# A change to a kernel

A Trainium2 kernel in Tile for eight cores. Each change is traced through the code before it is run; then its result is given, and at the end why.

## The inputs

From the reference program:

~~~python
kernel_name = 'mk_conv_preact_d2_conv_nchw256_r2_c597e8'
~~~

The reference program's inputs, by name, type and shape, before any split over the cores:

~~~text
x: bfloat16 [4, 128, 112, 112]
L0_conv_ln_gamma: bfloat16 [128]
L0_conv_ln_beta: bfloat16 [128]
L0_conv_w_qkv: bfloat16 [384, 128]
L0_conv_b_qkv: bfloat16 [384]
L0_conv_w_out: bfloat16 [128, 128]
L0_conv_b_out: bfloat16 [128]
L1_conv_Wqkv: bfloat16 [128, 384]
L1_conv_bqkv: bfloat16 [384]
L1_conv_dw_w: bfloat16 [128, 1, 3, 3]
L1_conv_dw_b: bfloat16 [128]
L1_conv_Wproj: bfloat16 [128, 128]
L1_conv_bproj: bfloat16 [128]
L1_conv_bn1_g: bfloat16 [128]
L1_conv_bn1_b: bfloat16 [128]
L1_conv_bn1_m: bfloat16 [128]
L1_conv_bn1_v: bfloat16 [128]
L1_conv_alpha1: bfloat16 [1]
L1_conv_Wfc1: bfloat16 [128, 1024]
L1_conv_bfc1: bfloat16 [1024]
L1_conv_Wfc2: bfloat16 [1024, 128]
L1_conv_bfc2: bfloat16 [128]
L1_conv_bn2_g: bfloat16 [128]
L1_conv_bn2_b: bfloat16 [128]
L1_conv_bn2_m: bfloat16 [128]
L1_conv_bn2_v: bfloat16 [128]
L1_conv_alpha2: bfloat16 [1]
~~~

## The kernel

This version passes the check below.

~~~python
from concourse import bass, mybir
from concourse.libnrt import PhysicalAddress, get_dma_mask_from_physical, logical_to_physical_core_id
from concourse.kernels.custom_comms.operand import DstId, remote_transfer
from concourse.masks import make_identity
F32 = mybir.dt.float32
BF = mybir.dt.bfloat16
ALU = mybir.AluOpType
AF = mybir.ActivationFunctionType
NT = 6272
WR = 896
def input_shard_spec():
    return {"x": (("core_a", "core_b"), None, "hbm", None)}
def chip_phys(arm):
    lg0 = arm.logical - arm.logical % 8
    return [logical_to_physical_core_id(lg, arm.node_id_4 & 1, trn_type="TRN2") for lg in range(lg0, lg0 + 8)]
def kernel(tc, ins, outs):
    nc = tc.nc
    x, out = ins["x"], outs[0]
    lpc = nc.allow_low_precision(reason="bf16 storage, fp32 accumulation")
    lpc.__enter__()
    V, A, P_, T = nc.vector, nc.scalar, nc.gpsimd, nc.tensor
    def mm(o, l, r, start=True, stop=True, tp=None):
        if tp is None:
            T.matmul(o, l, r, start=start, stop=stop)
        else:
            T.matmul(o, l, r, start=start, stop=stop, tile_position=tp)
    def exchange(dst, src):
        with tc.collective(replica_groups=[list(range(8))], shared_outs=[dst], sems=1) as cc:
            (recv,) = cc.sems
            inc = cc.remote_dma_broadcast_einops(dst, src, remote_sem=recv, repeat="R p f -> S p R f")
            cc.wait_inc(recv, inc, acquire=[dst])
    pid = V.partition_id()
    half = pid % 2
    pbase = (pid // 2) * 2
    pid_pe = T.partition_id()
    pbase_pe = (pid_pe // 2) * 2
    itop = nc.s_assert_within(8 + half * (pid - 9), 0, 8)
    ibot = nc.s_assert_within(pid + 1 + half * (7 - pid), 0, 8)
    with tc.sbuf_pool(name="const", bufs=1) as cp:
        rows = cp.tile([23, 128], BF, name="rows")
        rows0 = cp.tile([5, 128], BF, name="rows0")
        wpr = cp.tile([128, 128], BF, name="wpr")
        x1 = cp.tile([128, NT], BF, name="x1")
        t1 = cp.tile([128, NT], BF, name="t1")
        wq = cp.tile([128, 3, 128], BF, name="wq")
        wo = cp.tile([128, 128], BF, name="wo")
        W1 = cp.tile([128, 384], BF, name="W1")
        Wf1 = cp.tile([128, 1024], BF, name="Wf1")
        Wf2 = cp.tile([128, 8, 128], BF, name="Wf2")
        WP = cp.tile([128, 4, 128], BF, name="WP")
        dwb = cp.tile([128, 32, 9], BF, name="dwb")
        al = cp.tile([128, 2], BF, name="al")
        brow = cp.tile([128, 256], BF, name="brow")
        ident = cp.tile([128, 128], BF, name="ident")
        ones = cp.tile([128, 128], BF, name="ones")
        onesm = cp.tile([128, 1], BF, name="onesm")
        bones = cp.tile([128, 128], F32, name="bones")
        m01 = cp.tile([128, 2], F32, name="m01")
        ind = cp.tile([128, 2], BF, name="ind")
        mask16 = cp.tile([128, 32], F32, name="mask16")
        sm = cp.tile([128, 32], F32, name="sm")
        sm0 = cp.tile([128, 5], F32, name="sm0")
        epsc = cp.tile([128, 1], F32, name="epsc")
        negC = cp.tile([128, 1], F32, name="negC")
        WqT = cp.tile([128, 384], BF, name="WqT")
        Wc = cp.tile([128, 384], BF, name="Wc")
        woT = cp.tile([128, 128], BF, name="woT")
        svec = cp.tile([128, 16], F32, name="svec")
        smb = cp.tile([128, 8], BF, name="smb")
        st1 = cp.tile([128, 2], F32, name="st1")
        e1 = cp.tile([128, 8, 2], F32, name="e1")
        st2 = cp.tile([128, 2], F32, name="st2")
        e2 = cp.tile([128, 8, 2], F32, name="e2")
        bst = cp.tile([128, 14, 6], F32, name="bst")
        bst2 = cp.tile([128, 14, 6], F32, name="bst2")
        vecs = [("L0_conv_ln_gamma", 1), ("L0_conv_ln_beta", 1), ("L0_conv_b_qkv", 3), ("L0_conv_b_out", 1),
                ("L1_conv_bqkv", 3), ("L1_conv_dw_b", 1), ("L1_conv_bproj", 1), ("L1_conv_bn1_g", 1),
                ("L1_conv_bn1_b", 1), ("L1_conv_bn1_m", 1), ("L1_conv_bn1_v", 1), ("L1_conv_bfc1", 8),
                ("L1_conv_bfc2", 1), ("L1_conv_bn2_g", 1), ("L1_conv_bn2_b", 1), ("L1_conv_bn2_m", 1),
                ("L1_conv_bn2_v", 1)]
        col = {}
        off = 0
        for n, k in vecs:
            col[n] = off
            off += k
        def C(n, k=0):
            n = ("L0_conv_" if n in ("ln_gamma", "ln_beta", "b_qkv", "b_out") else "L1_conv_") + n
            return (sm0 if col[n] < 5 else sm)[:, col[n] + k:col[n] + k + 1]
        with tc.sbuf_pool(name="l0", bufs=1) as lp, tc.psum_pool(name="ps0", bufs=1) as pp:
            xs = lp.tile([128, NT], BF, name="xs")
            xf = x.rearrange("b c h w -> (b c) (h w)")
            make_identity(nc, ident[:])
            A.dma_start(out=wq[:], in_=ins["L0_conv_w_qkv"].rearrange("(j p) c -> p j c", p=128))
            for i, (n, k) in enumerate(vecs[:3]):
                A.dma_start(out=rows0[col[n]:col[n] + k, :], in_=ins[n].rearrange("(k p) -> k p", k=k))
            A.preload_act_table_set("natural_log_exp_and_others")
            for k in range(7):
                nc.sync.dma_start(out=xs[:, k * WR:(k + 1) * WR], in_=xf[:, k * WR:(k + 1) * WR])
            nc.sync.dma_start(out=rows[0:1, :], in_=ins["L0_conv_b_out"].rearrange("(k p) -> k p", k=1))
            nc.sync.dma_start(out=wo[:], in_=ins["L0_conv_w_out"][:, :])
            for i, (n, k) in enumerate(vecs):
                if i >= 4:
                    nc.sync.dma_start(out=rows[col[n] - 5:col[n] - 5 + k, :], in_=ins[n].rearrange("(k p) -> k p", k=k))
            nc.sync.dma_start(out=W1[:], in_=ins["L1_conv_Wqkv"][:, :])
            nc.sync.dma_start(out=al[:, 0:1], in_=ins["L1_conv_alpha1"].rearrange("(o a) -> o a", o=1).to_broadcast([128, 1]))
            nc.sync.dma_start(out=al[:, 1:2], in_=ins["L1_conv_alpha2"].rearrange("(o a) -> o a", o=1).to_broadcast([128, 1]))
            nc.sync.dma_start(out=brow[:], in_=ins["L1_conv_bqkv"].rearrange("(o n) -> o n", o=1)[:, 128:384].to_broadcast([128, 256]))
            nc.sync.dma_start(out=wpr[:], in_=ins["L1_conv_Wproj"][:, :])
            nc.sync.dma_start(out=Wf1[:], in_=ins["L1_conv_Wfc1"][:, :])
            nc.sync.dma_start(out=Wf2[:], in_=ins["L1_conv_Wfc2"].rearrange("(m p) o -> p m o", p=128))
            for s in range(4):
                nc.sync.dma_start(out=WP[32 * s:32 * s + 32], in_=ins["L1_conv_Wproj"].rearrange("(i e) o -> e i o", e=32))
                nc.sync.dma_start(out=dwb[32 * s:32 * s + 32].rearrange("p e t -> p (e t)"),
                                  in_=ins["L1_conv_dw_w"][32 * s:32 * s + 32].rearrange("e o a b -> o (e a b)").to_broadcast([32, 288]))
            NV = 2
            Vb = [lp.tile([128, 14, 4, 32], BF, name=f"Vb{i}") for i in range(NV)]
            idf = lp.tile([128, 128], F32, name="idf")
            cent = lp.tile([128, 128], F32, name="cent")
            P_.tensor_copy(idf[:], ident[:])
            P_.tensor_scalar(cent[:], ident[:], -1.0 / 128, None, op0=ALU.add)
            for i in range(NV):
                P_.memset(Vb[i][:], 0.0)
            V.memset(onesm[:], 1.0 / 128)
            V.memset(epsc[:], 1e-5)
            V.memset(negC[:], 0.0)
            V.memset(ind[:], 0.0)
            V.memset(ind[0:64, 0:1], 1.0)
            V.memset(ind[64:128, 1:2], 1.0)
            def masks():
                V.memset(ones[:], 1.0)
                b4 = lp.tile([128, 32], F32, name="b4")
                V.reduce_sum(b4[:], idf[:].rearrange("p (g k) -> p g k", k=4), axis=mybir.AxisListType.X)
                b16 = lp.tile([128, 8], F32, name="b16")
                V.reduce_sum(b16[:], idf[:].rearrange("p (g k) -> p g k", k=16), axis=mybir.AxisListType.X)
                V.tensor_scalar(b4[:], b4[:], 0.125, None, op0=ALU.mult)
                V.reduce_sum(m01[:], b16[:].rearrange("p (j t) -> p t j", t=2), axis=mybir.AxisListType.X)
                V.tensor_copy(bones[:].rearrange("p (g k) -> p g k", k=4), b4[:].rearrange("p (g o) -> p g o", o=1).to_broadcast([128, 32, 4]))
                V.tensor_scalar(mask16[:].rearrange("p (t k) -> p t k", t=2), m01[:].rearrange("p (t o) -> p t o", o=1).to_broadcast([128, 2, 16]), 0.25, None, op0=ALU.mult)
            def pa(nm="a"):
                return pp.tile([128, 512], F32, name=nm, tag="a", bufs=4)
            ps = pa()
            mm(ps[:, 0:5], rows0[:], ident[0:5, 0:5])
            A.activation(sm0[:], ps[:, 0:5], AF.Copy)
            ps = pa()
            for j in range(3):
                mm(ps[:, 128 * j:128 * j + 128], wq[:, j, :], ident[:])
            Wg = lp.tile([128, 384], F32, name="Wg")
            A.activation(Wg[:], ps[:, 0:384], AF.Copy, scale=C("ln_gamma"))
            A.activation(WqT[:], ps[:, 0:384], AF.Copy)
            ps = pa()
            mm(ps[:, 0:384], cent[:], Wg[:])
            A.activation(Wc[:, 0:128], ps[:, 0:128], AF.Copy, scale=0.25)
            A.activation(Wc[:, 128:256], ps[:, 128:256], AF.Copy)
            WvP = lp.tile([128, 2, 4, 16], BF, name="WvP")
            A.activation(WvP[:].rearrange("c p j d -> c j p d"), ps[:, 256:384].rearrange("c (j p d) -> c j p d", j=4, p=2), AF.Copy)
            P_.tensor_copy(smb[:, 0:1], C("ln_beta"))
            psq = pa()
            mm(psq[:, 0:1], WqT[:, 0:128], smb[:, 0:1])
            mm(psq[:, 1:2], WqT[:, 256:384], smb[:, 0:1])
            APC = [5, 8, 11]
            DPC = [i for i in range(14) if i not in APC]
            NA, ND = len(APC), len(DPC)
            asum = lp.tile([128, 2, NA], F32, name="asum")
            junk = lp.tile([128, 2 * NA, 448], BF, name="junk")
            for n, i in enumerate(DPC):
                V.bn_stats(bst[:, n, :], xs[:, 448 * i:448 * i + 448])
            for n, i in enumerate(APC):
                sl = slice(448 * i, 448 * i + 448)
                A.activation(junk[:, 2 * n, :], xs[:, sl], AF.Identity, accum_out=asum[:, 0, n:n + 1])
                A.activation(junk[:, 2 * n + 1, :], xs[:, sl], AF.Square, accum_out=asum[:, 1, n:n + 1])
            mv1 = lp.tile([128, 6], F32, name="mv1")
            V.bn_aggr(mv1[:, 0:2], bst[:, 0:ND, :])
            V.reduce_sum(mv1[:, 4:6], asum[:], axis=mybir.AxisListType.X)
            V.scalar_tensor_tensor(mv1[:, 1:2], mv1[:, 0:1], mv1[:, 0:1], mv1[:, 1:2], op0=ALU.mult, op1=ALU.add)
            V.tensor_scalar(mv1[:, 2:4], mv1[:, 0:2], ND / 14.0, None, op0=ALU.mult)
            V.scalar_tensor_tensor(st1[:], mv1[:, 4:6], 1.0 / NT, mv1[:, 2:4], op0=ALU.mult, op1=ALU.add)
            masks()
            bq = svec[:, 0:1]
            V.tensor_scalar(bq, psq[:, 0:1], C("b_qkv", 0), 0.25, op0=ALU.add, op1=ALU.mult)
            V.tensor_scalar(smb[:, 1:2], psq[:, 1:2], C("b_qkv", 2), None, op0=ALU.add)
            def warm(n, r):
                ps = pa()
                for _ in range(n):
                    mm(ps[:, 0:448], ident[:], r)
            warm(5, junk[:, 2 * NA - 1, :])
            bo = svec[:, 1:2]
            a1, a2, x1a, x1b, c2 = (svec[:, 6:7], svec[:, 7:8], svec[:, 8:9], svec[:, 9:10], svec[:, 10:11])
            bq1, bk1 = svec[:, 11:12], svec[:, 12:13]
            cs = cp.tile([128, 8], F32, name="cs")
            alf = lp.tile([128, 2], F32, name="alf")
            def late_prep():
                ps = pa()
                mm(ps[:, 0:23], rows[:], ident[0:23, 0:23])
                V.tensor_copy(sm[:, 5:28], ps[:, 0:23])
                ps = pa()
                mm(ps[:, 0:128], wo[:], ident[:])
                A.activation(woT[:], ps[:, 0:128], AF.Copy)
                ps = pa()
                mm(ps[:, 0:1], woT[:], smb[:, 1:2])
                V.tensor_scalar(bo, ps[:, 0:1], C("b_out"), None, op0=ALU.add)
            def l1_prep(stage):
                if stage == 0:
                    P_.tensor_copy(alf[:], al[:])
                    P_.tensor_copy(smb[:, 3:4], C("dw_b"))
                    for n, bn in enumerate(("bn1", "bn2")):
                        P_.tensor_copy(cs[:, n:n + 1], C(bn + "_v"))
                    A.activation(cs[:, 0:2], cs[:, 0:2], AF.Ln, bias=epsc[:])
                elif stage == 1:
                    A.activation(cs[:, 0:2], cs[:, 0:2], AF.Exp, scale=-0.5)
                    for n, (bn, a_) in enumerate((("bn1", a1), ("bn2", a2))):
                        P_.tensor_tensor(cs[:, 2:3], cs[:, n:n + 1], C(bn + "_g"), op=ALU.mult)
                        P_.tensor_tensor(a_, cs[:, 2:3], alf[:, n:n + 1], op=ALU.add)
                        P_.tensor_tensor(cs[:, 3:4], cs[:, 2:3], C(bn + "_m"), op=ALU.mult)
                        P_.tensor_tensor(cs[:, 4 + n:5 + n], C(bn + "_b"), cs[:, 3:4], op=ALU.subtract)
                else:
                    ps = pa()
                    mm(ps[:, 0:1], wpr[:], smb[:, 3:4])
                    V.tensor_tensor(cs[:, 7:8], ps[:, 0:1], C("bproj"), op=ALU.add)
                    V.scalar_tensor_tensor(c2, C("bfc2"), a2, cs[:, 5:6], op0=ALU.mult, op1=ALU.add)
            def gn_scale(e, s_ap, nb_ap, tag):
                w = lp.tile([128, 8], F32, name="gnw" + tag)
                p = pa()
                for i in range(2):
                    mm(p[:, 0:2], bones[:], e[:, bass.ds(pbase_pe + i, 1), :].rearrange("p a f -> p (a f)"), start=(i == 0), stop=(i == 1))
                V.tensor_copy(w[:, 2:4], p[:, 0:2])
                V.scalar_tensor_tensor(w[:, 4:5], w[:, 2:3], w[:, 2:3], w[:, 3:4], op0=ALU.mult, op1=ALU.subtract)
                V.tensor_scalar(w[:, 4:5], w[:, 4:5], -1.0, 0.0, op0=ALU.mult, op1=ALU.max)
                A.activation(w[:, 5:6], w[:, 4:5], AF.Ln, bias=epsc[:])
                A.activation(s_ap, w[:, 5:6], AF.Exp, scale=-0.5)
                V.scalar_tensor_tensor(nb_ap, w[:, 2:3], -1.0, s_ap, op0=ALU.mult, op1=ALU.mult)
            def stats_out(bs, st, tag):
                mv = lp.tile([128, 2], F32, name="mv" + tag)
                V.bn_aggr(mv[:], bs[:])
                V.tensor_copy(st[:, 0:1], mv[:, 0:1])
                V.scalar_tensor_tensor(st[:, 1:2], mv[:, 0:1], mv[:, 0:1], mv[:, 1:2], op0=ALU.mult, op1=ALU.add)
            exchange(e1[:], st1[:])
            s1, o1 = svec[:, 2:3], svec[:, 3:4]
            gn_scale(e1, s1, o1, "1")
            st = [dict() for _ in range(7)]
            GR = [(0, 8), (8, 6)]
            def tl(k, nm, shape, bufs, dt=BF):
                st[k][nm] = lp.tile(shape, dt, name=nm, tag=nm, bufs=bufs)
                return st[k][nm]
            def A1(k):
                g = tl(k, "g", [128, WR], 3)
                sq = tl(k, "sq", [128, WR], 2)
                (V if k < 1 else P_).tensor_scalar(g[:], xs[:, k * WR:(k + 1) * WR], s1, o1, op0=ALU.mult, op1=ALU.add)
                (V if k < 1 else P_).tensor_tensor(sq[:], g[:], g[:], op=ALU.mult)
            def A2(k):
                g, sq = st[k]["g"], st[k]["sq"]
                ps = pa()
                for c in range(7):
                    mm(ps[:, c:c + 1], g[:, 128 * c:128 * c + 128], onesm[:])
                for c in range(7):
                    mm(ps[:, 8 + c:9 + c], sq[:, 128 * c:128 * c + 128], onesm[:])
                ln = tl(k, "ln", [128, 3, 16], 2, F32)
                A.activation(ln[:, 0, :].rearrange("p (a b) -> p a b", a=2)[:, :, 0:7],
                             ps[:, 0:16].rearrange("p (a b) -> p a b", a=2)[:, :, 0:7], AF.Copy)
                E = V if k == 0 else P_
                E.tensor_tensor(ln[:, 1, 0:7], ln[:, 0, 0:7], ln[:, 0, 0:7], op=ALU.mult)
                E.tensor_tensor(ln[:, 1, 0:7], ln[:, 0, 8:15], ln[:, 1, 0:7], op=ALU.subtract)
                E.tensor_scalar(ln[:, 1, 0:7], ln[:, 1, 0:7], 0.0, None, op0=ALU.max)
            def A2b(k):
                ln = st[k]["ln"]
                rs = tl(k, "rs", [128, 8], 2)
                A.activation(ln[:, 2, 0:7], ln[:, 1, 0:7], AF.Ln, bias=epsc[:])
                A.activation(rs[:, 0:7], ln[:, 2, 0:7], AF.Exp, scale=-0.5)
            def spread(ps, lo, col):
                t = lo
                while t < lo + 448:
                    c = t // 128
                    e = min(lo + 448, 128 * c + 128)
                    mm(ps[:, t - lo:e - lo], col(c), ident[:, t - 128 * c:e - 128 * c])
                    t = e
            def A3(k):
                g, rs = st[k]["g"], st[k]["rs"]
                xn = tl(k, "xn", [128, WR], 2)
                xnv = xn[:].rearrange("p (w r c) -> p r w c", r=8, c=8)
                for hh in range(2):
                    ps = pa()
                    lo = 448 * hh
                    spread(ps, lo, lambda c: rs[:, c:c + 1].to_broadcast([128, 128]))
                    V.tensor_tensor(xnv[:, 4 * hh:4 * hh + 4], g[:, lo:lo + 448].rearrange("p (r w c) -> p r w c", r=4, c=8),
                                    ps[:, 0:448].rearrange("p (r w c) -> p r w c", r=4, c=8), op=ALU.mult)
            def KK(k, hh):
                w0, nw = GR[hh]
                lo, n = 64 * w0, 64 * nw
                xn = st[k]["xn"]
                if hh == 0:
                    tl(k, "Q", [128, WR], 2)
                    tl(k, "Km", [128, 14, 2, 64], 2)
                Km = st[k]["Km"]
                ps = pa()
                mm(ps[:, 0:n], Wc[:, 128:256], xn[:, lo:lo + n])
                ks = lp.tile([128, 512], BF, name="ks", tag="ks", bufs=2)
                A.activation(ks[:, 0:n], ps[:, 0:n], AF.Copy)
                kv = ks[:, 0:n].rearrange("p (w t) -> p w t", t=64)
                V.tensor_scalar(Km[:, w0:w0 + nw, 0, :], kv, m01[:, 0:1], None, op0=ALU.mult)
                V.tensor_scalar(Km[:, w0:w0 + nw, 1, :], kv, m01[:, 1:2], None, op0=ALU.mult)
            def QQ(k, hh):
                w0, nw = GR[hh]
                lo, n = 64 * w0, 64 * nw
                xn, Q = st[k]["xn"], st[k]["Q"]
                ps = pa()
                mm(ps[:, 0:n], Wc[:, 0:128], xn[:, lo:lo + n])
                A.activation(Q[:, lo:lo + n], ps[:, 0:n], AF.Identity, bias=bq)
            def VV(k, hh):
                w0, nw = GR[hh]
                lo, n = 64 * w0, 64 * nw
                xn = st[k]["xn"]
                vb = Vb[k % NV]
                ps = pa()
                for w in range(nw):
                    for p in range(2):
                        mm(ps[64 * p:64 * p + 64, 64 * w:64 * w + 64], xn[:, lo + 64 * w:lo + 64 * w + 64],
                           WvP[:, p].rearrange("c j d -> c (j d)"), tp=(0, 64 * p))
                vc = lp.tile([128, 512], BF, name="vc", tag="vc", bufs=2)
                V.tensor_copy(vc[:, 0:n], ps[:, 0:n])
                vcv = vc[:, 0:n].rearrange("p (w j d) -> p w j d", j=4, d=16)
                P_.tensor_copy(vb[0:64, w0:w0 + nw, :, 0:16], vcv[0:64])
                P_.tensor_copy(vb[64:128, w0:w0 + nw, :, 16:32], vcv[64:128])
            def SS(k, hh, jj):
                w0, nw = GR[hh]
                Q, Km = st[k]["Q"], st[k]["Km"]
                sp = st[k]["sp%d%d" % (hh, jj)] = pp.tile([128, 2, 512], F32, name="s", tag="s", bufs=2)
                for w in range(nw):
                    for j2 in range(2):
                        j = 2 * jj + j2
                        mm(sp[:, j2, 64 * w:64 * w + 64], Km[32 * j:32 * j + 32, w0 + w].rearrange("p a t -> p (a t)"),
                           Q[32 * j:32 * j + 32, 64 * (w0 + w):64 * (w0 + w) + 64], tp=(32 * j, 0))
            def EE(k, hh, jj):
                n = 64 * GR[hh][1]
                if jj == 0:
                    st[k]["P%d" % hh] = lp.tile([128, 4, n], BF, name="P%d" % hh, tag="P%d" % hh, bufs=2)
                Ph, sp = st[k]["P%d" % hh], st[k]["sp%d%d" % (hh, jj)]
                A.activation(Ph[:, 2 * jj:2 * jj + 2, :], sp[:, :, 0:n], AF.Exp, bias=negC[:])
            def PV(k, hh):
                w0, nw = GR[hh]
                lo, n = 64 * w0, 64 * nw
                Ph, vb = st[k]["P%d" % hh], Vb[k % NV]
                if hh == 0:
                    tl(k, "osb", [128, WR], 2)
                po = pa()
                for w in range(nw):
                    for j in range(4):
                        mm(po[32 * j:32 * j + 32, 64 * w:64 * w + 64], vb[:, w0 + w, j, :], Ph[:, j, 64 * w:64 * w + 64], tp=(0, 32 * j))
                A.activation(st[k]["osb"][:, lo:lo + n], po[:, 0:n], AF.Copy)
            def ZZ(k):
                zp = pa()
                for hh in range(2):
                    w0, nw = GR[hh]
                    Ph = st[k]["P%d" % hh]
                    for pr in range(nw // 2):
                        for j in range(4):
                            c = 8 * (w0 // 2 + pr) + 2 * j
                            mm(zp[:, c:c + 2], Ph[:, j, 128 * pr:128 * pr + 128], ind[:])
                rz = tl(k, "rz", [128, 56], 2)
                V.reciprocal(rz[:], zp[:, 0:56])
                rzx = tl(k, "rzx", [128, 7, 128], 2)
                (V if k == 6 else P_).tensor_copy(rzx[:].rearrange("p a (h d) -> p (a h) d", d=16), rz[:].rearrange("p (h o) -> p h o", o=1).to_broadcast([128, 56, 16]))
            def NO(k):
                rzx, o_sb = st[k]["rzx"], st[k]["osb"]
                on = tl(k, "on", [128, WR], 2)
                for hh in range(2):
                    lo = 448 * hh
                    ps = pa()
                    spread(ps, lo, lambda c: rzx[:, c, :])
                    V.tensor_tensor(on[:, lo:lo + 448], o_sb[:, lo:lo + 448], ps[:, 0:448], op=ALU.mult)
            def PR(k, hh):
                onv = st[k]["on"][:].rearrange("p (w r c) -> p r w c", r=8, c=8)
                for _ in range(1):
                    lo = k * WR + 448 * hh
                    ps = pa()
                    mm(ps[:, 0:448], woT[:], onv[:, 4 * hh:4 * hh + 4])
                    V.scalar_tensor_tensor(x1[:, lo:lo + 448], ps[:, 0:448], bo, xs[:, lo:lo + 448], op0=ALU.add, op1=ALU.add)
                    V.bn_stats(bst2[:, 2 * k + hh, :], x1[:, lo:lo + 448])
            def do(f, k, *a):
                if 0 <= k < 7:
                    f(k, *a)
            msch = tc.manual_schedule(engines={mybir.EngineType.PE, mybir.EngineType.Activation, mybir.EngineType.DVE})
            for t in range(-3, 7):
                if t == 1:
                    msch.__enter__()
                if t == 0:
                    SS(0, 0, 0)
                do(SS, t, 0, 1)
                do(EE, t, 0, 0)
                do(A1, t + 3)
                do(KK, t + 1, 0)
                do(PV, t - 1, 1)
                do(A2, t + 2)
                do(PR, t - 2, 0)
                do(SS, t, 1, 0)
                do(EE, t, 0, 1)
                do(QQ, t + 1, 0)
                do(ZZ, t - 1)
                do(VV, t + 1, 0)
                do(PR, t - 2, 1)
                if t == -2:
                    warm(3, st[0]["sq"][:, 0:448])
                do(SS, t, 1, 1)
                do(EE, t, 1, 0)
                do(KK, t + 1, 1)
                do(PV, t, 0)
                do(NO, t - 1)
                do(A2b, t + 2)
                if t in (2, 3, 4):
                    l1_prep(t - 2)
                if t >= 0:
                    do(SS, t + 1, 0, 0)
                do(EE, t, 1, 1)
                do(A3, t + 2)
                do(QQ, t + 1, 1)
                do(VV, t + 1, 1)
                if t == -3:
                    late_prep()
            PV(6, 1)
            ZZ(6)
            PR(5, 0)
            PR(5, 1)
            NO(6)
            PR(6, 0)
            PR(6, 1)
            msch.__exit__(None, None, None)
            stats_out(bst2, st2, "2")
            exchange(e2[:], st2[:])
            s2, o2 = svec[:, 4:5], svec[:, 5:6]
            gn_scale(e2, s2, o2, "2")
        l1ctx = tc.sbuf_pool(name="l1", bufs=1)
        lp = l1ctx.__enter__()
        with tc.psum_pool(name="ps1", bufs=1) as pp:
            W1s = lp.tile([128, 384], BF, name="W1s")
            V.tensor_scalar(W1s[:], W1[:], s2, None, op0=ALU.mult)
            V.tensor_copy(smb[:, 2:3], o2)
            V.tensor_scalar(smb[:, 4:5], st2[:, 0:1], float(NT), None, op0=ALU.mult)
            ps = pp.tile([128, 512], F32, name="k", tag="m", bufs=1)
            mm(ps[:, 384:385], W1[:, 0:128], smb[:, 2:3])
            mm(ps[:, 385:386], W1[:, 128:256], smb[:, 2:3])
            mm(ps[:, 0:256], smb[:, 2:3].to_broadcast([128, 128]), W1[:, 128:384])
            mm(ps[:, 256:384], smb[:, 4:5].to_broadcast([128, 128]), W1s[:, 256:384])
            V.tensor_tensor(bq1, ps[:, 384:385], C("bqkv", 0), op=ALU.add)
            nbk = lp.tile([128, 128], BF, name="nbk")
            bvr = lp.tile([128, 128], F32, name="bvr")
            svr = lp.tile([128, 128], F32, name="svr")
            V.scalar_tensor_tensor(nbk[:], ps[:, 0:128], -1.0, brow[:, 0:128], op0=ALU.mult, op1=ALU.subtract)
            V.tensor_tensor(smb[:, 5:6], ps[:, 385:386], C("bqkv", 1), op=ALU.add)
            gl = lp.tile([128, 1], BF, name="gl")
            A.activation(gl[:], s2, AF.Gelu)
            def l1_late():
                V.tensor_copy(bk1, smb[:, 5:6])
                V.tensor_tensor(bvr[:], ps[:, 128:256], brow[:, 128:256], op=ALU.add)
                V.tensor_copy(svr[:], ps[:, 256:384])
                V.tensor_tensor(cs[:, 6:7], cs[:, 7:8], o2, op=ALU.add)
                V.scalar_tensor_tensor(x1b, cs[:, 6:7], a1, cs[:, 4:5], op0=ALU.mult, op1=ALU.add)
                V.tensor_tensor(x1a, a1, s2, op=ALU.mult)
            qp = lp.tile([128, 58, 114], BF, name="qp")
            P_.memset(qp[:, :, 0:1], 0.0)
            P_.memset(qp[:, :, 113:114], 0.0)
            pay = lp.tile([128, 256], BF, name="pay")
            e3 = lp.tile([128, 9, 256], BF, name="e3")
            P_.memset(e3[:, 8, :], 0.0)
            pctx = pp.tile([128, 132], F32, name="ctx", tag="ctx", bufs=1)
            vvt = [lp.tile([128, 4, 130], BF, name=f"vv{i}") for i in range(3)]
            for i in range(3):
                P_.memset(vvt[i][:, :, 128:130], 1.0)
            def qproj(t):
                ps = pp.tile([128, 512], F32, name="q", tag="q", bufs=2)
                mm(ps[:, 0:448], W1s[:, 0:128], x1[:, 448 * t:448 * t + 448])
                dst = qp[:, 1 + 4 * t:5 + 4 * t, 1:113]
                src = ps[:, 0:448].rearrange("p (r c) -> p r c", c=112)
                if t % 3 == 2:
                    V.tensor_scalar(dst, src, bq1, 0.0, op0=ALU.add, op1=ALU.max)
                else:
                    A.activation(dst, src, AF.Relu, bias=bq1)
            qproj(0)
            qproj(13)
            P_.tensor_copy(pay[:, 32:144], qp[:, 1, 1:113])
            P_.tensor_copy(pay[:, 144:256], qp[:, 56, 1:113])
            for gidx in range(13):
                cks = list(range(4 * gidx, min(49, 4 * gidx + 4)))
                n = len(cks)
                pk = pp.tile([128, 4, 128], F32, name="pk", tag="pk", bufs=2)
                pv = pp.tile([128, 4, 128], F32, name="pv", tag="pv", bufs=2)
                for i, c in enumerate(cks):
                    mm(pk[:, i, :], x1[:, 128 * c:128 * c + 128], W1s[:, 128:256])
                    mm(pv[:, i, :], x1[:, 128 * c:128 * c + 128], W1s[:, 256:384])
                kk = lp.tile([128, 4, 128], BF, name="kk", tag="kk", bufs=3)
                vv = vvt[gidx % 3]
                V.tensor_tensor(kk[:, 0:n, :], pk[:, 0:n, :], nbk[:].rearrange("p (o d) -> p o d", o=1).to_broadcast([128, n, 128]), op=ALU.max)
                A.activation(vv[:, 0:n, 0:128], pv[:, 0:n, :], AF.Copy)
                for i, c in enumerate(cks):
                    mm(pctx[:, 0:129], kk[:, i, :], vv[:, i, 0:129], start=(c == 0), stop=(c == 48))
            l1_late()
            cw = lp.tile([128, 130], F32, name="cw")
            V.scalar_tensor_tensor(cw[:, 128:129], bk1, float(NT), pctx[:, 128:129], op0=ALU.mult, op1=ALU.add)
            V.scalar_tensor_tensor(cw[:, 0:128], svr[:], bk1, pctx[:, 0:128], op0=ALU.mult, op1=ALU.add)
            V.scalar_tensor_tensor(cw[:, 0:128], bvr[:], cw[:, 128:129], cw[:, 0:128], op0=ALU.mult, op1=ALU.add)
            for i in range(4):
                sl = slice(32 * i, 32 * i + 32)
                V.tensor_tensor(pay[sl, 0:32], cw[sl, sl], mask16[sl, :], op=ALU.mult)
            exchange(e3[:, 0:8, :], pay[:])
            for t in range(1, 13):
                qproj(t)
            V.tensor_copy(qp[:, 0, 1:113], e3[:, bass.ds(itop, 1), 144:256].rearrange("p a n -> p (a n)"))
            V.tensor_copy(qp[:, 57, 1:113], e3[:, bass.ds(ibot, 1), 32:144].rearrange("p a n -> p (a n)"))
            cx = lp.tile([128, 32], F32, name="cx")
            V.tensor_tensor(cx[:], e3[:, bass.ds(pbase, 1), 0:32].rearrange("p a n -> p (a n)"),
                            e3[:, bass.ds(pbase + 1, 1), 0:32].rearrange("p a n -> p (a n)"), op=ALU.add)
            Wt = lp.tile([128, 9, 32], BF, name="Wt")
            V.tensor_tensor(Wt[:], dwb[:].rearrange("p e t -> p t e"), cx[:].rearrange("p (o e) -> p o e", o=1).to_broadcast([128, 9, 32]), op=ALU.mult)
            xsc = lp.tile([128, NT], BF, name="xsc")
            for k in range(7):
                P_.tensor_scalar(xsc[:, k * WR:(k + 1) * WR], x1[:, k * WR:(k + 1) * WR], x1a, x1b, op0=ALU.mult, op1=ALU.add)
        with tc.psum_pool(name="ps2", bufs=1) as pp:
            ims = {}
            def bank():
                return pp.tile([128, 512], F32, name="c", tag="c", bufs=8)
            def conv(u):
                ns = 4 if u < 3 else 2
                pc = [bank() for _ in range(4)]
                for tap in range(9):
                    dy, dx = tap // 3, tap % 3
                    for i in range(4):
                        for s in range(ns):
                            r0 = 16 * u + 4 * s + dy
                            mm(pc[i][32 * s:32 * s + 32, 0:448], Wt[32 * i:32 * i + 32, tap, :],
                               qp[32 * i:32 * i + 32, r0:r0 + 4, dx:dx + 112], start=(tap == 0), stop=(tap == 8), tp=(32 * i, 32 * s))
                ims[u] = [lp.tile([128, 448], BF, name=f"im{i}", tag=f"im{i}", bufs=2) for i in range(4)]
                n = 32 * ns
                for i in range(4):
                    if i % 2 == 0:
                        A.activation(ims[u][i][0:n], pc[i][0:n, 0:448], AF.Copy)
                    else:
                        V.tensor_copy(ims[u][i][0:n], pc[i][0:n, 0:448])
            def proj(u):
                ns = 4 if u < 3 else 2
                im = ims[u]
                pr = [bank() for _ in range(ns)]
                for i in range(4):
                    for s in range(ns):
                        mm(pr[s][:, 0:448], WP[32 * s:32 * s + 32, i, :], im[i][32 * s:32 * s + 32, :], start=(i == 0), stop=(i == 3), tp=(32 * s, 0))
                for s in range(ns):
                    sl = slice(1792 * u + 448 * s, 1792 * u + 448 * s + 448)
                    if s == 3:
                        tm = lp.tile([128, 448], BF, name="tm", tag="tm", bufs=2)
                        A.activation(tm[:], pr[s][:, 0:448], AF.Copy, scale=a1)
                        P_.tensor_tensor(t1[:, sl], tm[:], xsc[:, sl], op=ALU.add)
                    else:
                        V.scalar_tensor_tensor(t1[:, sl], pr[s][:, 0:448], a1, xsc[:, sl], op0=ALU.mult, op1=ALU.add)
            wps = bank()
            for _ in range(8):
                mm(wps[:, 0:448], ident[:], qp[:, 9:13, 1:113])
            conv(0)
            for u in range(1, 4):
                conv(u)
                proj(u - 1)
            proj(3)
        l1ctx.__exit__(None, None, None)
        ffn_phase(tc, nc, mm, x1, t1, Wf1, Wf2, C, a2, c2, out)
def ffn_phase(tc, nc, mm, x1, t1, Wf1, Wf2, C, a2, c2, out):
    V, A = nc.vector, nc.scalar
    NCH = 7
    CW = NT // NCH
    with tc.sbuf_pool(name="ffn", bufs=1) as fp, tc.psum_pool(name="ps3", bufs=1) as pp:
        ys = [fp.tile([128, CW], BF, name=f"y{k}") for k in range(NCH)]
        rv = [fp.tile([128, 8, CW], BF, name=f"rv{k}") for k in range(NCH)]
        of = out.rearrange("b c (s h) w -> c b s (h w)", s=2)
        with tc.collective(replica_groups=[list(range(8))], shared_outs=[r[:] for r in rv], sems=NCH) as cc:
            for k in range(NCH):
                lo = CW * k
                h = fp.tile([128, 8, CW], BF, name="h", tag="h", bufs=2)
                r = fp.tile([128, CW], BF, name="r", tag="r", bufs=2)
                nc.gpsimd.tensor_scalar(x1[:, lo:lo + CW], x1[:, lo:lo + CW], c2, None, op0=ALU.add)
                V.scalar_tensor_tensor(r[:], t1[:, lo:lo + CW], a2, x1[:, lo:lo + CW], op0=ALU.mult, op1=ALU.add)
                for m in range(8):
                    ps = pp.tile([128, 2, 512], F32, name="f1", tag="f1", bufs=3)
                    for s in range(2):
                        mm(ps[:, s, 0:448], Wf1[:, 128 * m:128 * m + 128], t1[:, lo + 448 * s:lo + 448 * s + 448])
                    A.activation(h[:, m, :].rearrange("p (s n) -> p s n", s=2), ps[:, :, 0:448], AF.Gelu, bias=C("bfc1", m))
                for s in range(2):
                    p2 = pp.tile([128, 512], F32, name="f2", tag="f2", bufs=2)
                    for m in range(8):
                        mm(p2[:, 0:448], Wf2[:, m, :], h[:, m, 448 * s:448 * s + 448], start=(m == 0), stop=(m == 7))
                    V.scalar_tensor_tensor(ys[k][:, 448 * s:448 * s + 448], p2[:, 0:448], a2, r[:, 448 * s:448 * s + 448], op0=ALU.mult, op1=ALU.add)
            for arm in tc.SwitchCoreId([mybir.EngineType.Pool, mybir.EngineType.SP], n=128):
                phys_of = chip_phys(arm)
                me = arm.logical % 8
                pa = PhysicalAddress.from_phys(phys_of[0])
                mask = get_dma_mask_from_physical(arm.pa.phys, phys_of[0])
                for k in range(NCH):
                    cc.remote_dma_fused([remote_transfer(dst_ids=[DstId(rid=pa.rid, pnc=pa.pnc)], dma_engine_mask=mask,
                                                         remote_sem=cc.sems[k].sem, src=ys[k][:], dst=rv[k][:, me])])
                if me == 0:
                    tot = sum(bin(get_dma_mask_from_physical(p, phys_of[0])).count("1") for p in phys_of)
                    for k in range(NCH):
                        cc.wait_inc(cc.sems[k], tot, acquire=[rv[k][:]])
                        for b in range(4):
                            nc.sync.dma_start(out=of[:, b, :, k * CW:(k + 1) * CW], in_=rv[k][:, 2 * b:2 * b + 2, :])
~~~

## The check

Each version is built for the chip and then run in the instruction-level simulator with its race detector on. The run must end, and the outputs must be finite and agree with the reference within bounds. A version can fail by a data race, a semaphore race, a deadlock, NaN or inf, wrong values, a read of memory that it has not written, or a refusal by the build. The simulator fills memory that was never written with NaN and refuses most reads of bytes that still belong to an earlier tile. Tile gives a tile its slot at its first write; tiles of one tag take their slots in the order in which the code first writes them, while other ready work may be reordered; a deadlock over slots is found when the kernel is built.

## Change 1, to the kernel above

~~~diff
--- before.py
+++ after.py
@@ -7,6 +7,8 @@
 ALU = mybir.AluOpType
 AF = mybir.ActivationFunctionType
 NT = 6272
+SMAX = 78.0
+ZLO = 1e-25
 WR = 896
 def input_shard_spec():
     return {"x": (("core_a", "core_b"), None, "hbm", None)}
@@ -122,15 +124,18 @@
                 P_.memset(Vb[i][:], 0.0)
             V.memset(onesm[:], 1.0 / 128)
             V.memset(epsc[:], 1e-5)
-            V.memset(negC[:], 0.0)
+            onef = lp.tile([1, 128], F32, name="onef")
+            V.memset(onef[:], 1.0)
+            rzm = lp.tile([128, 56], BF, name="rzm")
             V.memset(ind[:], 0.0)
             V.memset(ind[0:64, 0:1], 1.0)
             V.memset(ind[64:128, 1:2], 1.0)
+            b16 = lp.tile([128, 8], F32, name="b16")
+            B16 = lp.tile([128, 128], F32, name="B16")
             def masks():
                 V.memset(ones[:], 1.0)
                 b4 = lp.tile([128, 32], F32, name="b4")
                 V.reduce_sum(b4[:], idf[:].rearrange("p (g k) -> p g k", k=4), axis=mybir.AxisListType.X)
-                b16 = lp.tile([128, 8], F32, name="b16")
                 V.reduce_sum(b16[:], idf[:].rearrange("p (g k) -> p g k", k=16), axis=mybir.AxisListType.X)
                 V.tensor_scalar(b4[:], b4[:], 0.125, None, op0=ALU.mult)
                 V.reduce_sum(m01[:], b16[:].rearrange("p (j t) -> p t j", t=2), axis=mybir.AxisListType.X)
@@ -188,6 +193,45 @@
             bq1, bk1 = svec[:, 11:12], svec[:, 12:13]
             cs = cp.tile([128, 8], F32, name="cs")
             alf = lp.tile([128, 2], F32, name="alf")
+            def shift_bound():
+                P_.tensor_copy(B16[:].rearrange("p (g k) -> p g k", k=16), b16[:].rearrange("p (g o) -> p g o", o=1).to_broadcast([128, 8, 16]))
+                bw = lp.tile([128, 12], F32, name="bw")
+                G = lp.tile([128, 2, 128], BF, name="G")
+                T1 = lp.tile([128, 256], BF, name="T1")
+                T2 = lp.tile([128, 128], F32, name="T2")
+                P_.tensor_copy(smb[:, 6:7], bq)
+                ps = pa()
+                for i in range(2):
+                    mm(ps[:, 128 * i:128 * i + 128], Wc[:, 128 * i:128 * i + 128], Wc[:, 128 * i:128 * i + 128])
+                for i in range(2):
+                    V.tensor_tensor(G[:, i, :], ps[:, 128 * i:128 * i + 128], B16[:], op=ALU.mult)
+                ps = pa()
+                mm(ps[:, 0:128], G[:, 1, :], G[:, 0, :])
+                mm(ps[:, 128:256], G[:, 0, :], G[:, 1, :])
+                V.tensor_copy(T1[:], ps[:, 0:256])
+                ps = pa()
+                mm(ps[:, 0:128], T1[:, 128:256], T1[:, 0:128])
+                mm(ps[:, 128:256], T1[:, 0:128], T1[:, 128:256])
+                mm(ps[:, 256:257], G[:, 1, :], smb[:, 6:7])
+                V.tensor_copy(T2[:], ps[:, 128:256])
+                V.tensor_tensor(bw[:, 1:2], ps[:, 256:257], bq, op=ALU.mult)
+                V.tensor_tensor(T2[:], ps[:, 0:128], T2[:], op=ALU.mult)
+                V.reduce_sum(bw[:, 0:1], T2[:], axis=mybir.AxisListType.X)
+                ps = pa()
+                mm(ps[:, 0:2], B16[:], bw[:, 0:2])
+                V.tensor_scalar(bw[:, 2:4], ps[:, 0:2], 1e-30, None, op0=ALU.max)
+                A.activation(bw[:, 4:6], bw[:, 2:4], AF.Ln)
+                A.activation(bw[:, 6:7], bw[:, 4:5], AF.Exp, scale=0.125)
+                A.activation(bw[:, 7:8], bw[:, 5:6], AF.Exp, scale=0.5)
+                V.tensor_scalar(bw[:, 8:9], bw[:, 6:7], 128.0, None, op0=ALU.mult)
+                V.scalar_tensor_tensor(bw[:, 8:9], bw[:, 7:8], 128.0 ** 0.5, bw[:, 8:9], op0=ALU.mult, op1=ALU.add)
+                ps = pa()
+                mm(ps[0:1, 0:128], bw[:, 8:9], idf[:])
+                V.reduce_max(bw[0:1, 9:10], ps[0:1, 0:128], axis=mybir.AxisListType.X)
+                ps = pa()
+                mm(ps[:, 0:1], onef[:], bw[0:1, 9:10])
+                V.tensor_scalar(bw[:, 10:11], ps[:, 0:1], -1.02, SMAX, op0=ALU.mult, op1=ALU.add)
+                V.tensor_scalar(negC[:], bw[:, 10:11], 0.0, None, op0=ALU.min)
             def late_prep():
                 ps = pa()
                 mm(ps[:, 0:23], rows[:], ident[0:23, 0:23])
@@ -355,7 +399,13 @@
                             c = 8 * (w0 // 2 + pr) + 2 * j
                             mm(zp[:, c:c + 2], Ph[:, j, 128 * pr:128 * pr + 128], ind[:])
                 rz = tl(k, "rz", [128, 56], 2)
-                V.reciprocal(rz[:], zp[:, 0:56])
+                zc = tl(k, "zc", [128, 56], 2, F32)
+                V.tensor_scalar(zc[:], zp[:, 0:56], 1e-30, None, op0=ALU.max)
+                V.reciprocal(rz[:], zc[:])
+                if k == 0:
+                    P_.tensor_copy(rzm[:], rz[:])
+                else:
+                    P_.tensor_tensor(rzm[:], rzm[:], rz[:], op=ALU.max)
                 rzx = tl(k, "rzx", [128, 7, 128], 2)
                 (V if k == 6 else P_).tensor_copy(rzx[:].rearrange("p a (h d) -> p (a h) d", d=16), rz[:].rearrange("p (h o) -> p h o", o=1).to_broadcast([128, 56, 16]))
             def NO(k):
@@ -414,6 +464,7 @@
                 do(VV, t + 1, 1)
                 if t == -3:
                     late_prep()
+                    shift_bound()
             PV(6, 1)
             ZZ(6)
             PR(5, 0)
@@ -422,6 +473,56 @@
             PR(6, 0)
             PR(6, 1)
             msch.__exit__(None, None, None)
+            def true_max(k, hh):
+                w0, nw = GR[hh]
+                n = 64 * nw
+                Q, Km = st[k]["Q"], st[k]["Km"]
+                Ph = st[k]["P%d" % hh] = lp.tile([128, 4, n], BF, name="P%d" % hh, tag="P%d" % hh, bufs=2)
+                for pr in range(nw // 2):
+                    for jj in range(2):
+                        sp = pp.tile([128, 2, 512], F32, name="s", tag="s", bufs=2)
+                        for j2 in range(2):
+                            j = 2 * jj + j2
+                            for w2 in range(2):
+                                w = w0 + 2 * pr + w2
+                                mm(sp[64 * w2:64 * w2 + 64, j2, 0:128], Q[32 * j:32 * j + 32, 64 * w:64 * w + 64],
+                                   Km[32 * j:32 * j + 32, w].rearrange("p a t -> p (a t)"), tp=(32 * j, 64 * w2))
+                        sv = sp[:, :, 0:128].rearrange("p a (b t) -> p a b t", t=64)
+                        mx = lp.tile([128, 2, 2], F32, name="mx", tag="mx", bufs=2)
+                        sd = lp.tile([128, 2, 2, 64], F32, name="sd", tag="sd", bufs=2)
+                        se = lp.tile([128, 2, 128], BF, name="se", tag="se", bufs=2)
+                        V.reduce_max(mx[:], sv, axis=mybir.AxisListType.X)
+                        for j2 in range(2):
+                            V.tensor_tensor(sd[:, j2], sv[:, j2], mx[:, j2].rearrange("p (b o) -> p b o", o=1).to_broadcast([128, 2, 64]), op=ALU.subtract)
+                        A.activation(se[:], sd[:].rearrange("p a b t -> p a (b t)"), AF.Exp)
+                        ps = pa()
+                        for j2 in range(2):
+                            mm(ps[:, 128 * j2:128 * j2 + 128], se[:, j2, :], ident[:])
+                        V.tensor_copy(Ph[:, 2 * jj:2 * jj + 2, 128 * pr:128 * pr + 128], ps[:, 0:256].rearrange("p (a q) -> p a q", a=2))
+            fl = lp.tile([128, 2], F32, name="fl")
+            fi = lp.tile([1, 1], mybir.dt.int32, name="fi")
+            V.reduce_max(fl[:, 0:1], rzm[:], axis=mybir.AxisListType.X)
+            ps = pa()
+            mm(ps[0:1, 0:128], fl[:, 0:1], idf[:])
+            V.reduce_max(fl[0:1, 1:2], ps[0:1, 0:128], axis=mybir.AxisListType.X)
+            V.tensor_scalar(fi[:], fl[0:1, 1:2], 1.0 / ZLO, None, op0=ALU.is_gt)
+            bad = nc.values_load(fi[0:1, 0:1], min_val=0, max_val=1)
+            with tc.If(bad != 0):
+                for k in range(7):
+                    A1(k)
+                    A2(k)
+                    A2b(k)
+                    A3(k)
+                    for hh in range(2):
+                        KK(k, hh)
+                        QQ(k, hh)
+                        VV(k, hh)
+                        true_max(k, hh)
+                        PV(k, hh)
+                    ZZ(k)
+                    NO(k)
+                    for hh in range(2):
+                        PR(k, hh)
             stats_out(bst2, st2, "2")
             exchange(e2[:], st2[:])
             s2, o2 = svec[:, 4:5], svec[:, 5:6]
~~~

### Trace

1. The hunks, in order.
 - (a) Constants `SMAX = 78.0` and `ZLO = 1e-25`.
 - (b) `V.memset(negC[:], 0.0)` goes. New `l0` tiles are `onef` [1,128] F32, `rzm` [128,56] BF and `B16` [128,128] F32, and `b16` moves out of `masks()`.
 - (c) `shift_bound()` touches `B16`, `bw`, `G`, `T1`, `T2`, `smb[:, 6:7]`, six PSUM tiles of tag `a`, and `negC`.
 - (d) `ZZ` gains `zc` (tag `zc`, two slots), the reciprocal now reads `zc`, and `rzm` is kept on GpSimd.
 - (e) `shift_bound()` is called at t = -3 after `late_prep()`.
 - (f) After `msch.__exit__` come `true_max`, `fl`, `fi`, `values_load` and a `tc.If` that repeats all seven bands, with tags `s`, `a`, `P0`, `P1`, `mx`, `sd` and `se`.

2. Who writes `negC` before its first read? The reader is `EE`: `AF.Exp, bias=negC[:]`, first at t = 0. The writer is now `V.tensor_scalar(negC[:], bw[:, 10:11], 0.0, None, op0=ALU.min)`, called at t = -3, so it is traced earlier and Tile records the dependency. It covers all of [128,1]. Closed.

3. Operands of `shift_bound`.
 - `b16` is written in `masks()`, called above, and `B16` has eight groups of 16, all 128 columns.
 - `smb` has 8 columns. Indices 0 to 5 are used elsewhere, so 6 is free, and it is written from `bq`, itself written after `masks()`.
 - `G` is filled for i = 0, 1, and `T1` over 256 columns.
 - `T2` receives `ps[:, 128:256]`, then the product with `ps[:, 0:128]`.
 - `bw` columns 0 and 1 are written before `mm(ps[:, 0:2], B16[:], bw[:, 0:2])`. Columns 2:4, 4:6, 6, 7 and 8 follow in order, and column 9 is written and read on partition 0 only. No column is read unwritten.

4. Could a Vector instruction take two PSUM inputs, or GpSimd touch PSUM? The Trainium skill allows VectorE one PSUM tensor input. The product uses `ps[:, 0:128]` with SBUF `T2`, and the G step uses `ps` with `B16`. GpSimd here reads only `b16` and `bq`. Matrix dtypes match in each matmul: bf16 with bf16, and F32 with F32 (`B16`/`bw`, `bw`/`idf`, `onef`/`bw`). Shapes: `bw[:, 8:9]` with `idf` gives [1,128], and `onef` [1,128] with [1,1] gives [128,1]. All legal.

5. Is the bound correct, so that `negC` cannot spoil values? With Gq and Gk masked per head, `T1` holds GkGq and GqGk. The next products are A = (GkGq)² and its transpose (GqGk)². The elementwise product row-summed is (A²)ii, whose sum per head is trace((GkGq)^4). Its 1/8 power bounds the largest singular value of the head's Q-K map. A normalised token has squared norm at most 128, so 128 times that bounds the quadratic part, and sqrt(128) times the bias part bounds the rest. `negC` = min(0, 78 - 1.02·bound). The score plus shift is thus at most about 78, and exp(78) is near 7e33, finite in bf16; a sum of 64 stays below 1e36. A uniform shift cancels in normalisation. The floor 1e-30 before Ln prevents Ln(0) and guards a slightly negative trace. Finite and consistent.

6. Can the new tag-`a` tiles deadlock on four slots? The order is gn_scale's tile, three in `late_prep`, six in `shift_bound`, then band 0's. Each tile of `shift_bound` is drained by Vector work needing only earlier tiles, SBUF values and Scalar Ln/Exp. `gn_scale` waits on the first exchange, whose input `st1` needs none of the later tiles. No cycle. The call precedes `msch.__enter__()` at t = 1, so no manual order binds it.

7. `ZZ`. `zc` [128,56] takes all of `zp[:, 0:56]`; the last pair is c = 8·6 + 6 = 54, covering 54:56. `tl(k, "zc", [128, 56], 2, F32)` fits the signature. `rz` at most 1e30 fits bf16. For k = 0 `rzm` is copied, so it is written before the k = 1 max reads it. `rz` has two slots; slot reuse at k = 2 waits on the GpSimd readers of k = 0, which depend only on that band's reciprocal. The manual DVE order puts `zc` before the reciprocal, as written. No loop.

8. Flag path. `rzm` is reduced to `fl[:, 0:1]`, the matmul with `idf` turns it into a row, and `reduce_max` writes `fl[0:1, 1:2]`. `fi` int32 is 0 or 1 by `is_gt` against 1e25, within `min_val=0, max_val=1`. `values_load` reads a written [1,1] tile. Its builder code is not printed, so its internals cannot be checked here.

9. The `If` body must build whether or not it is taken. `true_max`: `Q[32j:32j+32, 64 columns]` stationary and `Km` [32,128] moving give [64,128] at partitions 64·w2, with tp = (32j, 64·w2). Row start matches the SBUF partitions 0/32/64/96, and column start 0 or 64 matches the output.
 - Do different row tiles share a bank? `sp` [128,2,512] F32 is two banks, and `j2` selects the bank. One bank receives only one j; w2 = 0 and 1 are column tiles in different quadrants. Between two matmuls, the Trainium skill names only different row tiles in one bank as a collision, so this is clean.
 - PSUM stays at 4 banks of `a` plus 2×2 of `s`, which is 8.

10. Semantics of `true_max`. `sp` partitions are queries of two windows and columns are (a, t). `reduce_max` over t gives `mx` [128,2,2]; the subtraction uses one PSUM input per `j2`; `se` is [128,2,128]. The matmul with `ident` transposes to keys in partitions and queries in columns. `Ph[:, 2jj:2jj+2, 128pr:128pr+128]` is the layout that `PV` and `ZZ` read. For hh = 0, pr = 0..3 covers 512; for hh = 1, pr = 0..2 covers 384. Fully written.

11. Slots inside the `If`: each band runs serially; `g` has three slots, `s` two, `a` four, and each user drains its tile before needing a later one. Nothing first written inside is read outside; `x1`, `bst2` and `rzm` already hold values if the block is skipped. `Vb` off-blocks keep their zeros. If taken, `PR` recomputes `x1` from the intact `xs`, and `bst2` again. No collective lies inside, so a flag that differs among cores does not unbalance an exchange.

12. Space: the additions are a few KiB in `l0`, where `xs`, `Vb` and the band tiles come to far less than the roughly 208 KiB usable. `l0` closes before `l1` and `ffn`. Closed.

13. Weighing. No race, unwritten read or illegal operand was found. The riskiest new access is `values_load(fi[0:1, 0:1])` feeding the `If`, with tile slots crossing that block; the write `V.tensor_scalar(fi[:], ...)` and the pre-written `x1` and `bst2` close it on the printed lines. What remains is builder treatment of a large conditional body. The forecast is a pass.

Verdict before the run: it passes the check (chance of passing: 77 in 100).

### Result

The version was refused by the build.

~~~text
AssertionError: tensor_tensor on nc.gpsimd: max with in0 dt.bfloat16, in1 dt.bfloat16 and out dt.bfloat16 has no Pool-engine datapath: with a floating-point out the Pool engine runs only pow, or add, subtract and mult on floating-point inputs (neuron-cc: NCC_IBIR766 "the Pool engine only supports pow/add/subtract/mult for float TensorTensor", or NCC_IXCG966 / NCC_IXCG083 when in0 is a 32- or 64-bit integer); use nc.vector.tensor_tensor
~~~

## Trying a fix

The message says that `tensor_tensor` on `nc.gpsimd` with `max`, both inputs and the output `dt.bfloat16`, has no Pool-engine datapath; for a floating-point output only pow, add, subtract and mult remain. Only one printed line has that form: `P_.tensor_tensor(rzm[:], rzm[:], rz[:], op=ALU.max)` in `ZZ`, added by hunk (d). `rzm` and `rz` are both BF, and `ZZ(1)` is the first call that takes the else branch. The other `P_.tensor_tensor` lines use mult, add or subtract, and the `P_.tensor_copy` for k = 0 is another instruction. A repair can keep the running maximum on an engine that has `max`. VectorE just wrote `rz`, so it can take this line, leaving the test against `1.0 / ZLO` intact.

~~~diff
--- before.py
+++ after.py
@@ -406,5 +406,5 @@
                     P_.tensor_copy(rzm[:], rz[:])
                 else:
-                    P_.tensor_tensor(rzm[:], rzm[:], rz[:], op=ALU.max)
+                    V.tensor_tensor(rzm[:], rzm[:], rz[:], op=ALU.max)
                 rzx = tl(k, "rzx", [128, 7, 128], 2)
                 (V if k == 6 else P_).tensor_copy(rzx[:].rearrange("p a (h d) -> p (a h) d", d=16), rz[:].rearrange("p (h o) -> p h o", o=1).to_broadcast([128, 56, 16]))
~~~

VectorE runs `max` on two SBUF bf16 tiles that start at the same partition. The manual DVE order gains one instruction per band after the reciprocal; at k = 1 it also waits for the GpSimd copy of band 0, which needs only the earlier `rz`, so no cycle arises. Space is unchanged. The refusal came before `values_load` and the large `If` body were traced, so a second fault there may still show; a pass is more likely than not. Chance of passing: 66 in 100.

The patched version passed the check.

The run confirms that the moved maximum builds and passes with the rest of the change; the patched version was not run on a chip. The patch cures the fault for the check and keeps the flag's test. It gives up GpSimd's share of this update, which now stands in the manual DVE order. The forecast's "one instruction per band" is off: band 0 keeps its copy, so six are added. The result does not show whether the `If` path ran.

## Why change 1 failed

What decides the case is the engine's list of ALU operations for this instruction form, given by the build's message: shape, memory and the tile's contents do not enter into it. Before the change no printed GpSimd `tensor_tensor` asked for a maximum, and the one two-tensor maximum, which writes `kk`, stood on `V`.

On a chip. The build refuses this version, so no program exists and nothing reaches a chip.

The trace in hindsight. Step 7 went wrong. It treated the update of `rzm` only as a question of write order, "so it is written before the k = 1 max reads it", and took it for granted that GpSimd can run max on two tensors. Step 4 ends "All legal", yet it checked PSUM access, matmul dtypes and shapes within `shift_bound` and the matrix steps, not which ALU op each engine is given.

The printed code gave a hint. Every other two-tensor op on `P_` or `nc.gpsimd` is add, subtract or mult. The max in `A2` that runs there is a `tensor_scalar`, `E.tensor_scalar(ln[:, 1, 0:7], ln[:, 1, 0:7], 0.0, None, op0=ALU.max)`.

Step 13's statement that no illegal operand was found gave no cover, since it weighed the `If` and its flag and not the op. Step 10's 512 and 384 columns and step 7's 54:56 recount correctly, and the patched version, which leaves those lines alone, passed.

To carry over. When a change adds a two-tensor op on GpSimd, check the ALU op itself, and not only dtype and memory, against Pool's list for floating-point output (pow, or add, subtract and mult on floating-point inputs); a max that works as `tensor_scalar` there says nothing about `tensor_tensor`.
